# A change to a kernel

A Trainium2 kernel in raw Bass. Each change is traced through the code before it is run; then its result is given, and at the end why.

## The inputs

From the reference program:

~~~python
kernel_name = 'mk_adj_ffn_d4_adj_r2_d029d0'
~~~

The reference program's inputs, by name, type and shape:

~~~text
x: float32 [32, 256, 128]
adj: float32 [256, 256]
L0_gnn_W1: float32 [128, 128]
L0_gnn_b1: float32 [128]
L0_gnn_W2: float32 [128, 128]
L0_gnn_b2: float32 [128]
L0_ffn_gate_w: float32 [128, 8]
L0_ffn_gate_b: float32 [8]
L0_ffn_W1: float32 [8, 128, 256]
L0_ffn_b1: float32 [8, 256]
L0_ffn_W2: float32 [8, 256, 128]
L0_ffn_b2: float32 [8, 128]
L1_gnn_W1: float32 [256, 128]
L1_gnn_b1: float32 [256]
L1_gnn_g1: float32 [256]
L1_gnn_be1: float32 [256]
L1_gnn_W2: float32 [128, 256]
L1_gnn_b2: float32 [128]
L1_gnn_g2: float32 [128]
L1_gnn_be2: float32 [128]
L1_ffn_W_gat: float32 [128, 16]
L1_ffn_att_src: float32 [4, 4]
L1_ffn_att_dst: float32 [4, 4]
L1_ffn_b_gat: float32 [16]
L1_ffn_ln_gamma: float32 [16]
L1_ffn_ln_beta: float32 [16]
L1_ffn_W1: float32 [4, 128, 256]
L1_ffn_b1: float32 [4, 256]
L1_ffn_W2: float32 [4, 256, 128]
L1_ffn_b2: float32 [4, 128]
L1_ffn_edge_index: int32 [2, 524288]
L2_gnn_Wg0: float32 [128, 128]
L2_gnn_bg0: float32 [128]
L2_gnn_Wg1: float32 [128, 128]
L2_gnn_bg1: float32 [128]
L2_gnn_Wih: float32 [4, 512, 128]
L2_gnn_Whh: float32 [4, 512, 128]
L2_gnn_bih: float32 [4, 512]
L2_gnn_bhh: float32 [4, 512]
L2_ffn_router_w1: float32 [128, 64]
L2_ffn_router_b1: float32 [64]
L2_ffn_router_w2: float32 [64, 6]
L2_ffn_router_b2: float32 [6]
L2_ffn_expert_w1: float32 [6, 128, 128]
L2_ffn_expert_b1: float32 [6, 128]
L2_ffn_expert_w2: float32 [6, 128, 128]
L2_ffn_expert_b2: float32 [6, 128]
L2_ffn_expert_w3: float32 [6, 128, 128]
L2_ffn_expert_b3: float32 [6, 128]
L3_gnn_W_lin: float32 [128, 128]
L3_gnn_W_val: float32 [128, 128]
L3_gnn_a: float32 [4, 32]
L3_gnn_W_out: float32 [128, 128]
L3_gnn_src: int32 [256]
L3_gnn_dst: int32 [256]
L3_ffn_Wg: float32 [128, 8]
L3_ffn_bg: float32 [8]
L3_ffn_bias: float32 [8]
L3_ffn_W1: float32 [8, 128, 256]
L3_ffn_b1: float32 [8, 256]
L3_ffn_W2: float32 [8, 256, 128]
L3_ffn_b2: float32 [8, 128]
~~~

## The kernel

This version passes the check below. Parts that the changes do not touch are left out, as marked.

~~~python
from contextlib import ExitStack
import numpy as np
import concourse.bass as bass
from concourse import mybir
P = 128
B, N, D = 32, 256, 128
HALF = N // P
TOK = B * N
T = TOK // P
GRP = 4
NG = T // GRP
COLS = GRP * P
# ... lines 13 to 15 left out
I32 = mybir.dt.int32
# ... lines 17 to 21 left out
    def __init__(self, eng, sem, start=0):
        self.eng, self.sem, self.start, self.n = eng, sem, start, 0
# ... lines 24 to 26 left out
    def free(self, ins):
        self.n += 1
        ins.then_inc(self.sem, 1)
class Scope:
    def __init__(self, nc, tag):
        self.nc, self.tag, self.ctx = nc, tag, ExitStack()
# ... lines 33 to 36 left out
    def sb(self, name, shape, dt=F32):
        return self.ctx.enter_context(self.nc.sbuf_tensor(f"{self.tag}_{name}", shape, dt))
    def ps(self, name, shape, dt=F32):
        return self.ctx.enter_context(self.nc.psum_tensor(f"{self.tag}_{name}", shape, dt))
    def sem(self, name):
        return self.nc.alloc_semaphore(name=f"{self.tag}_{name}")
    def sems(self, *names):
        return [self.sem(n) for n in names]
# ... lines 45 to 60 left out
        (zeroed, made, loaded) = c.sems("zeroed", "made", "loaded")
        with nc.Block() as block:
            @block.sync
            def _(sp):
                sp.dma_start(g.adj[:, :, :], adj.rearrange("(h p) n -> p h n", p=P)).then_inc(loaded, 16)
                sp.wait_ge(loaded, 16)
# ... lines 67 to 97 left out
            def _(sp):
                dst = out.rearrange("b (h p) d -> p (b h) d", p=P)
                sp.dma_start(dst[:, 0:T // 2, :], g.x[:, 0:T // 2, :]).then_inc(stored, 16)
                sp.dma_start(dst[:, T // 2:T, :], g.x[:, T // 2:T, :]).then_inc(stored, 16)
                sp.wait_ge(stored, 32)
BLOCK = 16
# ... lines 104 to 107 left out
        self.width, self.block = width, P // width
# ... lines 109 to 147 left out
        stats_done, aggr_done, std_done, dve_step, norm_ready, dve_xn, act_xn, transposed, copied, loaded = s.sems(
            "stats_done", "aggr_done", "std_done", "dve_step", "norm_ready", "dve_xn", "act_xn", "transposed", "copied", "loaded")
# ... lines 150 to 158 left out
                def _(sp):
                    if route is not None:
                        sp.dma_start(*route.score, allow_slow_non_contiguous=True).then_inc(score_in, 16)
                    if deep:
                        sp.dma_start(*route.hidden[:2], allow_slow_non_contiguous=True).then_inc(hidden_in, 16)
                    for dst, src in loads:
                        sp.dma_start(dst, src, allow_slow_non_contiguous=True).then_inc(loaded, 16)
                    sp.wait_ge(loaded, 16 * len(loads))
            if route is not None:
                @block.gpsimd
                def _(pool):
                    nc.gpsimd.memset(padded[:, :], 0.0).then_inc(cleared, 1)
                    pool.wait_ge(cleared, 1)
                    pool.wait_ge(score_in, 16)
                    for t in range(route.block):
                        at = t * (P + route.width)
                        nc.gpsimd.tensor_copy(padded[:, at:at + route.E], route.score[0]).then_inc(padded_done, 1)
# ... lines 176 to 284 left out
    for sel, m, src in ((sel1, m1, l), (sel2, m2, tmp)):
# ... lines 286 to 296 left out
def gates(nc, g, tag, E, kind, b2, logits=None, score_bias=None, scores=None, choice=None):
# ... lines 298 to 312 left out
        (dve_step, exp_in, exp_out, gate_ready, spread_mm, spread_done, gt_mm, gt_copied, bias_mm, bias_added) = s.sems(
            "dve_step", "exp_in", "exp_out", "gate_ready", "spread_mm", "spread_done", "gt_mm", "gt_copied", "bias_mm", "bias_added")
# ... lines 315 to 388 left out
        py = s.ps("py", [P, 2, GRP, P])
# ... lines 390 to 416 left out
            def _(act):
                act.sem_inc(h_ready, 4)
                with act.Fori(0, NG) as i:
                    for e in range(E):
                        act.wait_ge(y_ready, i * E + e + 1)
                        for c in range(CH):
                            n = e * CH + c
                            act.wait_ge(up_ready, i * UPS + n + 1)
                            nc.scalar.activation(h[:, e % 2, c, :], pu[:, n % 4, :], func,
                                                 bias=b1[:, n:n + 1]).then_inc(h_ready, 1)
# ... lines 427 to 472 left out
        both = s.sb("both", [P, E, SPARSE])
# ... lines 474 to 478 left out
        base = s.sb("base", [P, E])
# ... lines 480 to 487 left out
        py = s.ps("py", [P, 2, GRP, P])
# ... lines 489 to 772 left out
def load_experts(nc, g, s, tag, W1, b1, W2, b2):
    E, _, H = W1.shape
# ... lines 775 to 790 left out
            def _(sp):
                for dst, src in pairs:
                    sp.dma_start(dst, src, allow_slow_non_contiguous=True).then_inc(loaded, 16)
                sp.wait_ge(loaded, 16 * len(pairs))
# ... lines 795 to 800 left out
        py = s.ps("py", [P, 2, GRP, P])
# ... lines 802 to 875 left out
            def _(pe):
                for n, (dst, src) in enumerate(jobs):
                    if n >= 2:
                        pe.wait_ge(copied, n - 1)
                    q, p = dst.shape
                    nc.tensor.transpose(tp[0:q, n % 2, 0:p], src, g.ident[0:p, 0:p]).then_inc(turned, 1)
            @block.scalar
            def _(act):
                for n, (dst, src) in enumerate(jobs):
                    act.wait_ge(turned, n + 1)
                    q, p = dst.shape
                    nc.scalar.activation(dst, tp[0:q, n % 2, 0:p], ACT.Copy).then_inc(copied, 1)
def aggregate_T(nc, g, tag, src, M, outT, func):
    with Scope(nc, tag) as s:
        acc = s.ps("acc", [P, 4, COLS])
# ... lines 891 to 893 left out
            def _(pe):
                for i in range(NG):
                    if i >= 4:
                        pe.wait_ge(moved, i - 3)
                    for b in range(2):
                        for h in range(HALF):
                            last = nc.tensor.matmul(acc[:, i % 4, bass.ts(b, N)], src[:, i * GRP + 2 * b + h, :],
                                                    M[:, h, :], start=(h == 0), stop=(h == HALF - 1))
                    last.then_inc(summed, 1)
            @block.scalar
            def _(act):
                with act.Fori(0, NG // 4) as quad:
                    for j in range(4):
                        i = quad * 4 + j
                        act.wait_ge(summed, i + 1)
                        nc.scalar.activation(outT[:, bass.ds(quad * (4 * COLS) + j * COLS, COLS)], acc[:, j, :],
                                             func).then_inc(moved, 1)
def linear_T(nc, g, tag, ins, W, outs, func, bias, stats=None):
    K, M = len(ins), len(outs)
    with Scope(nc, tag) as s:
        acc = s.ps("acc", [P, 4, COLS])
        done, moved = s.sems("done", "moved")
        per = 4 // M
        counted = s.sem("counted")
        with nc.Block() as block:
            if stats is not None:
                @block.vector
                def _(dve):
                    for i in range(NG):
                        for m in range(M):
                            dve.wait_ge(moved, 4 + i * M + m + 1)
                            nc.vector.bn_stats(stats[:, m, i, :], outs[m][:, bass.ts(i, COLS)]).then_inc(counted, 1)
                    dve.wait_ge(counted, M * NG)
            @block.tensor
            def _(pe):
                pe.sem_inc(moved, 4)
                with pe.Fori(0, NG // per) as turn:
                    for j in range(per):
                        cols = bass.ds(turn * (per * COLS) + j * COLS, COLS)
                        for m in range(M):
                            pe.wait_ge(moved, turn * 4 + j * M + m + 1)
                            for k in range(K):
                                last = nc.tensor.matmul(acc[:, j * M + m, :], W[k][:, bass.ts(m, P)], ins[k][:, cols],
                                                        start=(k == 0), stop=(k == K - 1))
                            last.then_inc(done, 1)
            @block.scalar
            def _(act):
                with act.Fori(0, NG // per) as turn:
                    for j in range(per):
                        cols = bass.ds(turn * (per * COLS) + j * COLS, COLS)
                        for m in range(M):
                            act.wait_ge(done, turn * 4 + j * M + m + 1)
                            nc.scalar.activation(outs[m][:, cols], acc[:, j * M + m, :], func,
                                                 bias=bias[:, m:m + 1]).then_inc(moved, 1)
def to_tokens(nc, g, tag, inT, W, bias, dst, add=False):
    with Scope(nc, tag) as s:
        acc = s.ps("acc", [P, 4, GRP, P])
        done, moved = s.sems("done", "moved")
        with nc.Block() as block:
            @block.tensor
            def _(pe):
                for i in range(NG):
                    if i >= 4:
                        pe.wait_ge(moved, i - 3)
                    for k in range(GRP):
                        cols = bass.ts(i * GRP + k, P)
# ... lines 960 to 977 left out
def aggregate_into_x(nc, g, tag, src, M):
    with Scope(nc, tag) as s:
        acc = s.ps("acc", [P, 2, HALF, GRP, P])
# ... lines 981 to 985 left out
            def _(pe):
                for i in range(B // GRP):
                    if i >= 2:
                        pe.wait_ge(added, i - 1)
                    for nh in range(HALF):
                        for h in range(HALF):
                            last = nc.tensor.matmul(acc[:, i % 2, nh, :, :], M[:, h, bass.ts(nh, P)],
                                                    srcv[:, bass.ts(i, GRP), h, :], start=(h == 0), stop=(h == HALF - 1))
                    last.then_inc(done, 1)
# ... lines 995 to 1010 left out
def batch_norm(nc, g, tag, chunks, gamma, beta, func, stats, W=None, outs=None, bias=None, out_stats=None):
    M = len(chunks)
    with Scope(nc, tag) as s:
# ... lines 1014 to 1017 left out
        acc = s.ps("acc", [P, 4, COLS])
        aggr_done, std_done, dve_step, affine_ready, applied, done, moved, counted = s.sems(
            "aggr_done", "std_done", "dve_step", "affine_ready", "applied", "done", "moved", "counted")
        with nc.Block() as block:
            @block.vector
            def _(dve):
# ... lines 1024 to 1041 left out
                else:
                    for i in range(NG):
                        dve.wait_ge(done, i + 1)
                        out = g.x[:, bass.ts(i, GRP), :]
                        nc.vector.tensor_tensor(out, out, acc[:, i % 4, :].rearrange("p (k d) -> p k d", k=GRP), ALU.add).then_inc(moved, 1)
            @block.scalar
            def _(act):
                act.wait_ge(aggr_done, M)
                nc.scalar.activation(std[:, :], mv[:, :, 1], ACT.Sqrt, bias=g.eps5[:, :]).then_inc(std_done, 1)
                act.wait_ge(affine_ready, 1)
                for i in range(NG):
                    for m in range(M):
                        y = chunks[m][:, bass.ts(i, COLS)]
                        nc.scalar.activation(y, y, func, bias=sh[:, m:m + 1], scale=sc[:, m:m + 1]).then_inc(applied, 1)
# ... lines 1056 to 1087 left out
        dve_step, deg_done, root_done, diag_done, row_done = s.sems("dve_step", "deg_done", "root_done", "diag_done", "row_done")
# ... lines 1089 to 1110 left out
            def _(act):
                act.wait_ge(deg_done, 1)
                nc.scalar.activation(dinv[:, :], dinv[:, :], ACT.Sqrt).then_inc(root_done, 1)
            @block.tensor
            def _(pe):
                pe.wait_ge(diag_done, HALF)
                for h in range(HALF):
                    last = nc.tensor.matmul(drow[:, bass.ts(h, P)], g.ones[:, :], tmp[:, h, 0:P], start=True, stop=True)
                last.then_inc(row_done, 1)
def lstm_skips(nc, g, tag, hT, WihT, WhhT, bias):
    MAXW = B * (N // 2)
    with Scope(nc, tag) as s:
# ... lines 1123 to 1129 left out
        acc = s.ps("acc", [P, 2, 4, COLS])
        gates_mm, gates_act, cell_done, tanh_done, state_done, dve_step, xs_done = s.sems(
            "gates_mm", "gates_act", "cell_done", "tanh_done", "state_done", "dve_step", "xs_done")
# ... lines 1133 to 1165 left out
            def _(pool):
                for m, n in enumerate(apart):
                    p, st, b0, bb = work[n]
                    pool.wait_ge(state_done, last_writer(n) + 1)
                    if m >= XB:
                        pool.wait_ge(gates_mm, apart[m - XB] + 1)
                    nc.gpsimd.tensor_copy(wide(xs[:, m % XB, :], n).rearrange("p (b w) -> p b w", b=bb),
                                          nodes(n, st)).then_inc(xs_done, 1)
# ... lines 1174 to 1240 left out
def sum_bias(nc, tag, a, b):
    with Scope(nc, tag) as s:
        summed = s.sem("summed")
        with nc.Block() as block:
            @block.vector
            def _(dve):
                nc.vector.tensor_tensor(a, a, b, ALU.add).then_inc(summed, 1)
def lstm_weights(nc, g, s, w, n):
# ... lines 1249 to 1257 left out
    ]
# ... lines 1259 to 1264 stand in the diff
SUB = 8
SHIFT_ROOM = 70.0
def leaky(nc, link, out, z, slope=0.2):
    link(nc.vector.scalar_tensor_tensor(out, z, slope, z, ALU.mult, ALU.max))
KEY_BASE = 0x20000000
FEW = 2
LISTED = 320
DEEP = 5
# ... lines 1273 to 1276 left out
def edge_tables(nc, g, s):
    C = g.edges.shape[1] // P
# ... lines 1279 to 1281 left out
    t.C, t.CH = C, C // W
    t.L1, t.L2, t.H1 = t.CH * LIVE, LISTED, t.CH * SEEN
    t.R = C + t.L1 + t.L2
    g.pos = s.sb("e_pos", [P, t.L2], I32)
    g.pair = s.sb("e_pair", [P, t.L2, 2], I32)
# ... lines 1287 to 1292 stand in the diff
SLICE = 1024
STARTS = 8
def edge_work(nc, t, s):
    C, L1, L2, H1 = t.C, t.L1, t.L2, t.H1
    t.rest = s.sb("rest", [P, t.R])
    t.seen = s.sb("seen", [P, C])
    t.rest_i, t.seen_i = t.rest[:, :].bitcast(I32), t.seen[:, :].bitcast(I32)
    t.hl = s.sb("hl", [P, H1])
    t.tops = s.sb("tops", [P, 2, C // SLICE + 1])
    t.loaded = s.sem("loaded")
class EdgeLists:
# ... lines 1304 to 1308 left out
        self.hi = k.sb("hi", [P, SLICE], I32)
# ... lines 1310 to 1324 left out
        self.base = k.sb("base", [P, L2])
# ... lines 1326 to 1330 left out
        self.link = None
        self.credit = 0.0
        self.num_at = None
    def constants(self, pool):
        nc, t = self.nc, self.t
        nc.gpsimd.iota(self.col[:, :, :], [[0, SLICE // t.W], [1, t.W]], base=1, channel_multiplier=0,
                       allow_small_or_imprecise_dtypes=True).then_inc(self.made, 1)
# ... lines 1338 to 1342 left out
        nc.gpsimd.affine_select(out=self.tril[:, :], in_=self.tril[:, :], compare_op=ALU.is_gt, fill=0.0, base=0,
                                pattern=[[1, P]], channel_multiplier=-1).then_inc(self.made, 1)
        nc.gpsimd.iota(self.spare[:, :], [[P, t.L2]], base=T * ROOM, channel_multiplier=1,
                       allow_small_or_imprecise_dtypes=True).then_inc(self.made, 1)
    def loads(self, sp):
        g, t = self.g, self.t
        sp.dma_start(t.rest_i[:, 0:t.C], g.edges[0, :].rearrange("(p c) -> p c", p=P)).then_inc(t.loaded, 16)
        sp.dma_start(t.seen_i, g.edges[1, :].rearrange("(p c) -> p c", p=P)).then_inc(t.loaded, 16)
        src = self.x_in.rearrange("b (h p) d -> p (b h) d", p=P)
        sp.dma_start(g.x[:, 0:T // 2, :], src[:, 0:T // 2, :]).then_inc(g.x_loaded, 16)
        sp.dma_start(g.x[:, T // 2:T, :], src[:, T // 2:T, :]).then_inc(g.x_loaded, 16)
    def stores(self, sp):
# ... lines 1355 to 1360 left out
        sp.dma_start(g.rest, self.t.rest_i).then_inc(self.kept, 16)
# ... lines 1362 to 1364 left out
    def lane_starts(self, pe):
        pe.wait_ge(self.made, 3)
# ... lines 1367 to 1369 left out
        self.link = Chain(dve, self.step)
# ... lines 1371 to 1384 left out
        nc, link = self.nc, self.link
# ... lines 1386 to 1402 left out
    def program(self, dve):
        nc, g, t, link, step = self.nc, self.g, self.t, self.link, self.step
        tt, ts, stt = nc.vector.tensor_tensor, nc.vector.tensor_scalar, nc.vector.scalar_tensor_tensor
        C, L1, L2, R = t.C, t.L1, t.L2, t.R
        LAST = TOK - 1
        rest, rest_i, seen, seen_i = t.rest, t.rest_i, t.seen, t.seen_i
        near, live, hi = self.near[:, :], self.live[:, :], self.hi[:, :]
        dve.wait_ge(t.loaded, 32)
        dve.wait_ge(self.made, 1)
        col = self.col[:, :, :].rearrange("p a b -> p (a b)")
        for c in range(C // SLICE):
            cols = slice(c * SLICE, (c + 1) * SLICE)
# ... lines 1415 to 1489 left out
        dve.wait_ge(self.made, 3)
# ... lines 1491 to 1503 left out
        link.free(nc.vector.tensor_reduce(t.tops[:, 0, 2:3], rest[:, C:R], AX.X, ALU.max))
        yield 1.2
        yield from self.collect(dve, t.hl, t.seen[:, :], t.CH, t.SEEN, 0.2)
        for c in range(2):
            half = slice(c * C // 2, (c + 1) * C // 2)
# ... lines 1509 to 1522 stand in the diff
        rep = k.sb("rep", [P, P, TURN], BF16)
        ohl = k.sb("ohl", [P, 2, P, TURN], BF16)
        ohh = k.sb("ohh", [P, 2, T, TURN], BF16)
        zeros = k.sb("zeros", [P, T], BF16)
# ... lines 1527 to 1535 stand in the diff
                               allow_small_or_imprecise_dtypes=True).then_inc(made, 1)
                nc.gpsimd.memset(zeros[:, :], 0.0).then_inc(made, 1)
                pool.wait_ge(top_done, 1)
                nc.gpsimd.partition_all_reduce(topall[:, :], top[:, :], P, bass.bass_isa.ReduceOp.max).then_inc(topall_done, 1)
            @block.vector
            def _(dve):
                ts = nc.vector.tensor_scalar
# ... lines 1543 to 1568 stand in the diff
                link(ts(trips_i[:, :], top[:, 1:2], float(C // (2 * TURN) - 1), 1.0, ALU.mult, ALU.add))
                dve.sem_inc(rest_ready, 1)
# ... lines 1571 to 1577 stand in the diff
                dve.wait_ge(hist_done, 1)
                nc.vector.tensor_copy(g.counts[:, :], hist[:, 0:T])
            @block.tensor
# ... lines 1581 to 1595 stand in the diff
                with pe.Fori(0, trips) as i:
                    for j in range(2):
                        pe.wait_ge(rest_ready, i * 2 + j + 2)
                        count(j).then_inc(rest_used, 1)
                nc.tensor.matmul(hist[:, 0:T], rep[:, :, 0], zeros[:, :], start=False, stop=True).then_inc(hist_done, 1)
def scatter_edge(nc, g, pool, j):
    group, sem = j // 8, g.scattered[j // 8 % 4]
    if j % 8 == 0 and group >= 4:
        pool.wait_ge(sem, 128 * (group // 4))
    nc.gpsimd.indirect_dma_start(
        out=g.sorted, out_offset=bass.IndirectOffsetOnAxis(ap=g.pos[:, j:j + 1].bitcast(U32), axis=0),
        in_=g.pair[:, j, :], in_offset=None).then_inc(sem, 16)
def gat_scores(nc, g, tag, ph, att_src, att_dst, b_gat, ln_g, ln_b, scores, lstm):
    LAST = TOK - 1
    TURN = 2 * FEW
    R = g.rest.shape[1]
    table_s = nc.dram_tensor(f"{tag}_table_s", [TOK + 1, ROWS], F32, kind="Internal").ap()
    table_d = nc.dram_tensor(f"{tag}_table_d", [TOK, 2 * HEADS], F32, kind="Internal").ap()
    wide = [P, T, HEADS]
    full = [P, T, HEADS, EXP]
    with Scope(nc, tag) as s:
        rows = s.sb("rows", [P, T, ROWS])
        drows = s.sb("drows", [P, T, 2 * HEADS])
        wself = s.sb("wself", [P, T, HEADS])
        wlast = s.sb("wlast", [P, T, HEADS])
# ... lines 1621 to 1630 stand in the diff
            top = n.sb("top", [P, HEADS])
            topall = n.sb("topall", [P, HEADS])
            z = n.sb("z", [P, T, HEADS])
# ... lines 1634 to 1639 stand in the diff
            (nothing_done,) = n.sems("nothing_done")
            with nc.Block() as block:
                @block.sync
                def _(sp):
# ... lines 1644 to 1649 stand in the diff
                                 g.sorted[0:T * ROOM, :].rearrange("(t p c) w -> p t (c w)", p=P, c=DEEP)).then_inc(slots_loaded, 16)
                    sp.wait_ge(nothing_done, 2)
# ... lines 1652 to 1656 left out
                    sp.dma_start(last_row[:, :], table_s[LAST, :].partition_broadcast(P)).then_inc(last_loaded, 16)
                @block.gpsimd
# ... lines 1659 to 1664 stand in the diff
                def _(dve):
                    link = Chain(dve, dve_step)
# ... lines 1667 to 1675 left out
                    dve.sem_inc(top_done, 1)
                    link(nc.vector.tensor_tensor(z[:, :, :], rows[:, :, 0:HEADS], drows[:, :, 0:HEADS], ALU.add))
                    leaky(nc, link, z[:, :, :], z[:, :, :])
                    dve.wait_ge(topall_done, 1)
# ... lines 1680 to 1682 left out
                    link(nc.vector.scalar_tensor_tensor(drows[:, :, HEADS:], z2[:, :, :], -SHIFT_ROOM, z[:, :, :],
                                                        ALU.add, ALU.max))
# ... lines 1685 to 1690 stand in the diff
                    leaky(nc, link, z2[:, :, :], z2[:, :, :])
                    link(nc.vector.tensor_tensor(wlast[:, :, :], z2[:, :, :], drows[:, :, HEADS:], ALU.subtract))
                    dve.sem_inc(exp_in, 1)
                @block.scalar
                def _(act):
                    for k, w in enumerate((wself, wlast)):
                        act.wait_ge(exp_in, k + 1)
                        nc.scalar.activation(w[:, :, :], w[:, :, :], ACT.Exp).then_inc(exp_out, 1)
        with Scope(nc, tag + "r") as k:
            word = k.sb("word", [P, 2, 3, FEW], I32)
            low = k.sb("low", [P, 2, FEW])
            high = k.sb("high", [P, 2, FEW])
# ... lines 1703 to 1708 left out
            ohl = k.sb("ohl", [P, 2, P])
            ohh = k.sb("ohh", [P, 2, T])
            prod = k.sb("prod", [P, 2, ROWS, T])
            zeros = k.sb("zeros", [P, COLS])
            acc = k.ps("acc", [P, 3 * COLS])
            (marks, dve_step, zeros_done, idx_ready, exp_in, exp_out, hot_ready, hot_used, sums_done, loop_step) = k.sems(
# ... lines 1715 to 1717 left out
            with nc.Block() as block:
                @block.vector
                def _(dve):
# ... lines 1721 to 1734 left out
                    with dve.Fori(0, turns) as i:
                        link = Chain(dve, loop_step, i * STEPS)
                        for j in range(2):
# ... lines 1738 to 1757 left out
                            indices(j, bass.ds((i + 1) * TURN + j * FEW, FEW)).then_inc(idx_ready, 1)
                            for c in range(FEW):
                                b = c % 2
                                dve.wait_ge(hot_used, i * TURN + j * FEW + c + 1)
# ... lines 1762 to 1765 left out
                                nc.vector.tensor_tensor(prod[:, b, :, :],
                                                        ohh[:, b, :].unsqueeze(1).to_broadcast([P, ROWS, T]),
                                                        msg[:, j, c, :].unsqueeze(2).to_broadcast([P, ROWS, T]),
                                                        ALU.mult).then_inc(hot_ready, 1)
# ... lines 1770 to 1773 left out
                def _(pool):
                    turns = load(pool)
                    with pool.Fori(0, turns) as i:
                        for j in range(2):
                            pool.wait_ge(idx_ready, i * 2 + j + 1)
                            pool.sem_inc(marks, 1)
                            for c in range(FEW):
                                for out, table, idx, sem in ((rs, table_s, sidx, sources[j]), (rd, table_d, didx, targets[j])):
# ... lines 1782 to 1784 left out
                                    ).then_inc(sem, 16)
                @block.scalar
                def _(act):
                    turns = load(act)
                    with act.Fori(0, turns) as i:
                        for j in range(2):
                            act.wait_ge(exp_in, i * 2 + j + 1)
                            nc.scalar.activation(ex[:, j, :, :], ex[:, j, :, :], ACT.Exp).then_inc(exp_out, 1)
                @block.tensor
                def _(pe):
# ... lines 1795 to 1798 left out
                    pe.sem_inc(hot_used, 2)
                    turns = load(pe)
                    with pe.Fori(0, turns) as i:
                        for c in range(TURN):
                            pe.wait_ge(hot_ready, i * TURN + c + 1)
                            for c0, c1 in banks:
                                last = nc.tensor.matmul(acc[:, c0 * T:c1 * T], ohl[:, c % 2, :],
                                                        prod[:, c % 2, c0:c1, :].rearrange("p c t -> p (c t)"),
                                                        start=False, stop=False)
                            last.then_inc(hot_used, 1)
# ... lines 1809 to 1814 stand in the diff
            rs = k.sb("rs", [P, RB, DEEP, ROWS])
            ident16 = k.sb("ident16", [P, P], BF16)
            hot16 = k.sb("hot16", [P, 2, DEEP, P], BF16)
            hot = k.sb("hot", [P, HB, DEEP, P])
            hotT = k.sb("hotT", [P, 2, DEEP, P])
# ... lines 1820 to 1828 stand in the diff
            gathered = k.sems("gathered0", "gathered1", "gathered2", "gathered3")
# ... lines 1830 to 1836 stand in the diff
                    pool.wait_ge(slots_loaded, 16)
                    for t in range(T):
# ... lines 1839 to 1841 left out
                        for c in range(DEEP):
# ... lines 1843 to 1847 left out
                def _(dve):
                    tt = nc.vector.tensor_tensor
                    link = Chain(dve, dve_step)
                    dve.wait_ge(slots_loaded, 16)
                    nc.vector.tensor_copy(ident16[:, :], g.ident[:, :]).then_inc(ident_done, 1)
                    def one_hot(t):
                        if t >= HB:
                            dve.wait_ge(acc_done, t - HB + 1)
                            dve.wait_ge(hot16_set, t - HB + 1)
                        for c in range(DEEP):
# ... lines 1858 to 1863 stand in the diff
                        b = t % 2
                        dve.wait_ge(aims_done, t + 1)
                        dve.wait_ge(gathered[t % RB], 16 * DEEP * (t // RB + 1))
# ... lines 1867 to 1869 left out
                        link(nc.vector.tensor_scalar(by[:, 0, :, :], z[:, b, :, :], 0.2, None, ALU.mult))
                        link(tt(z[:, b, :, :], z[:, b, :, :], by[:, 0, :, :], ALU.max))
# ... lines 1872 to 1881 stand in the diff
                        mine = sums[:, PER * k3:PER * k3 + n, :]
                        tt(mine, mine, acc[:, k3, 0:n * ROWS].rearrange("p (t c) -> p t c", c=ROWS), ALU.add)
                @block.scalar
                def _(act):
# ... lines 1886 to 1892 left out
                    def narrow(t):
# ... lines 1894 to 1897 left out
                        nc.scalar.activation(hot16[:, b, :, :], hot[:, t % HB, :, :], ACT.Copy).then_inc(hot16_set, 1)
# ... lines 1899 to 1914 left out
                def _(pe):
                    def turn(t):
# ... lines 1917 to 1920 left out
                        for c in range(DEEP):
                            last = nc.tensor.transpose(turned[b][:, bass.ts(c, P)], hot16[:, b, c, :], ident16[:, :])
                        last.then_inc(turned_done, 1)
                    def targets(t):
# ... lines 1925 to 1927 left out
                            pe.wait_ge(z_set, t - 1)
# ... lines 1929 to 1934 stand in the diff
                    targets(0)
                    for t in range(T):
                        if t + 2 < T:
# ... lines 1938 to 1949 stand in the diff
            t4 = f.sb("t4", [P, T, HEADS, EXP])
# ... lines 1951 to 1957 left out
                def _(sp):
                    for k, src_v in enumerate((b_gat, ln_g, ln_b)):
                        sp.dma_start(vec[:, k, :], src_v.partition_broadcast(P)).then_inc(loaded, 16)
                @block.tensor
                def _(pe):
                    for n, (dst, src) in enumerate(lstm.turns):
                        if n >= 2:
                            pe.wait_ge(copied, n - 1)
                        nc.tensor.transpose(tp[:, n % 2, 0:P], src, g.ident[:, :]).then_inc(turned, 1)
                @block.scalar
                def _(act):
                    for n, (dst, src) in enumerate(lstm.turns):
                        act.wait_ge(turned, n + 1)
                        nc.scalar.activation(dst, tp[:, n % 2, 0:P], ACT.Copy).then_inc(copied, 1)
                    act.wait_ge(root_in, 1)
                    nc.scalar.activation(v[:, :], v[:, :], ACT.Sqrt, bias=g.eps5[:, :], scale=1.0 / HE).then_inc(root_out, 1)
# ... lines 1974 to 2010 left out
def edge_attention(nc, g, tag, W_lin, W_val, a, W_out, src, dst):
# ... lines 2012 to 2014 left out
    with Scope(nc, tag) as s:
# ... lines 2016 to 2024 left out
        both = s.sb("both", [P, HALF, E])
# ... lines 2026 to 2107 left out
                def _(act):
                    act.wait_ge(log_in, 1)
                    nc.scalar.activation(lg[:, :], lg[:, :], ACT.Ln, bias=eps8[:, :]).then_inc(log_out, 1)
# ... lines 2111 to 2122 left out
        with Scope(nc, tag + "m") as k:
# ... lines 2124 to 2128 left out
            low = k.sb("low", [P, 1])
            exT = k.sb("exT", [P, EC, BH])
            ps = k.ps("ps", [P, B, EC, HEADS])
# ... lines 2132 to 2135 left out
             loop_step) = k.sems("dve_step", "leaky_done", "dots_done", "sc_done", "turned", "exp_in", "exp_out",
# ... lines 2137 to 2169 left out
                def _(act):
                    act.wait_ge(exp_in, 1)
                    nc.scalar.activation(ex[:, :], ex[:, :], ACT.Exp).then_inc(exp_out, 1)
# ... lines 2173 to 2208 left out
        dve_step, deg_done, root_done, diag_done, row_done = s.sems("dve_step", "deg_done", "root_done", "diag_done", "row_done")
# ... lines 2210 to 2240 left out
            def _(act):
                act.wait_ge(deg_done, 1)
                nc.scalar.activation(dinv[:, :], dinv[:, :], ACT.Sqrt).then_inc(root_done, 1)
            @block.tensor
            def _(pe):
                pe.wait_ge(diag_done, HALF)
                for h in range(HALF):
                    last = nc.tensor.matmul(drow[:, bass.ts(h, P)], g.ones[:, :], tmp[:, h, 0:P], start=True, stop=True)
                last.then_inc(row_done, 1)
STEP_ROOM, STRIP_ROOM = (1.0, 1.4), 2.6
LOADING = 6
def tridiagonalise(nc, g, tag, Bm, As, VV, dL, eL, lists):
# ... lines 2253 to 2255 left out
    with Scope(nc, tag) as s:
# ... lines 2257 to 2266 left out
        base = s.sb("base", [P, HALF])
# ... lines 2268 to 2312 left out
            def _(sp):
                lists.loads(sp)
                lists.stores(sp)
                sp.wait_ge(g.x_loaded, 32)
# ... lines 2317 to 2546 left out
def apply_reflections(nc, g, tag, VV, X):
    SQUARINGS = 7
    with Scope(nc, tag) as s:
# ... lines 2550 to 2552 left out
        R = s.sb("R", [P, HALF, P])
        low = s.sb("low", [P, P])
# ... lines 2555 to 2563 left out
        mm_done, dve_step, low_done, ready = s.sems("mm_done", "dve_step", "low_done", "ready")
        with nc.Block() as block:
            @block.gpsimd
            def _(pool):
                nc.gpsimd.affine_select(out=low[:, :], in_=g.ones[:, :], compare_op=ALU.is_gt, fill=0.0, base=0,
                                        pattern=[[-1, P]], channel_multiplier=1).then_inc(low_done, 1)
# ... lines 2570 to 2652 left out
        (dve_step,) = s.sems("dve_step")
# ... lines 2654 to 2668 left out
def eigenvalues(nc, g, tag, dL, eL, lam):
    H = P // 2
    PER = N // H
    W = PER * POINTS
    M = N // 2
# ... lines 2674 to 2704 left out
        ps = s.sb("ps", [P, W])
# ... lines 2706 to 2718 left out
         under_set, total_done) = s.sems("dve_step", "kk_done", "coeffs_set", "shifts_set", "scaled", "rows", "a_rows", "signed",
# ... lines 2720 to 2904 left out
        hot = s.sb("hot", [P, HALF, N])
# ... lines 2906 to 2926 left out
        last = s.sb("last", [P, PAIRS])
# ... lines 2928 to 2939 left out
         norm_out) = s.sems("dve_step", "pivot_step", "squares", "ne2_set", "nl_set", "filled", "top_in", "top_out", "rte_in",
# ... lines 2941 to 2958 left out
            def _(pe):
                pe.wait_ge(top_in, 1)
                nc.tensor.matmul(psum_top[:, :], g.ones[:, :], top[:, :], start=True, stop=True).then_inc(top_out, 1)
# ... lines 2962 to 3177 left out
        mm_done, copied, dve_step = s.sems("mm_done", "copied", "dve_step")
# ... lines 3179 to 3445 left out
~~~

## The check

Each version is built for the chip and then run in the instruction-level simulator with its race detector on. The run must end, and the outputs must be finite and agree with the reference within bounds. A version can fail by a data race, a semaphore race, a deadlock, NaN or inf, wrong values, a read of memory that it has not written, or a refusal by the build. The simulator fills memory that was never written with NaN and refuses most reads of bytes that still belong to an earlier tile. The race detector takes semaphore waits and drains, with what follows from them, as order. Queue order serves between TensorE's matmuls and transposes, except in the row-tile case below; on another engine it does not order a compute instruction's write after an earlier compute instruction's read, whatever the distance. It also counts as data races, when nothing orders them, two engines on one PSUM bank and 32-partition quadrant, reads included; two matmuls from different row tiles of one tiling mode into one bank and quadrant; and two Pool instructions in which different Q7 cores both read or both write the same 16 partitions, the cores being counted from each operand's start partition. A wait on an engine's compute instruction covers its earlier compute instructions. Most reads of SBUF or PSUM bytes last written under another tensor's name are refused, padding included.

## Change 1, to the kernel above

~~~diff
--- before.py
+++ after.py
@@ -1259,6 +1259,7 @@
     lstm.turns = [(dst[:, a, bass.ts(k, P)], raw[:, m, a, k, :])
                   for m, dst in enumerate((lstm.WihT, lstm.WhhT)) for a in range(NP) for k in range(K)]
     return loads
+COUNT, COUNTS = 12, 128
 HEADS, EXP = 4, 4
 HE = HEADS * EXP
 ROWS = HE + HEADS
@@ -1287,6 +1288,7 @@
     g.counts = s.sb("e_counts", [P, T])
     g.rest_turns = s.sb("e_rest_turns", [P, 1], I32)
     g.sorted = nc.dram_tensor("e_sorted", [T * ROOM + t.L2 * P, 2], I32, kind="Internal").ap()
+    g.hits = nc.dram_tensor("e_hits", [P, t.H1], F32, kind="Internal").ap()
     g.rest = nc.dram_tensor("e_rest", [P, t.R], I32, kind="Internal").ap()
     g.scattered = s.sems("e_scattered0", "e_scattered1", "e_scattered2", "e_scattered3")
     return t
@@ -1509,14 +1511,19 @@
             link.free(nc.vector.tensor_reduce(t.tops[:, 1, c:c + 1], seen[:, half], AX.X, ALU.max))
             yield 2.2
         dve.wait_ge(step, link.n)
+def edge_numbers(nc, low, high, src, hi, hj, link):
+    ts = nc.vector.tensor_scalar
+    link(ts(hi, src, -1.0, None, ALU.add))
+    link.free(ts(hj, hi, 7, P - 1, ALU.logical_shift_right, ALU.bitwise_and))
+    link.free(ts(hi, hi, 14, None, ALU.logical_shift_right))
+    link.eng.wait_ge(link.sem, link.start + link.n)
+    link.free(nc.vector.tensor_copy(low, hj))
+    link.free(nc.vector.tensor_copy(high, hi))
+    link.eng.wait_ge(link.sem, link.start + link.n)
 def edge_counts(nc, g, t):
-    C, H1 = t.C, t.H1
+    C = t.C
     TURN = 2 * SUB
     with Scope(nc, "egl") as k:
-        hi = k.sb("hi", [P, H1], I32)
-        hj = k.sb("hj", [P, H1], I32)
-        low = k.sb("low", [P, H1], BF16)
-        high = k.sb("high", [P, H1], BF16)
         top = k.sb("top", [P, 2])
         topall = k.sb("topall", [P, 2])
         trips_i = k.sb("trips_i", [P, 1], I32)
@@ -1527,9 +1534,13 @@
         rl_i = k.sb("rl_i", [P, 2, 2 * TURN], I32)
         rl = k.sb("rl", [P, 2, 2 * TURN], BF16)
         hist = k.ps("hist", [P, 512])
-        (dve_step, made, top_done, topall_done, hot_ready, hot_used, rest_ready, rest_used, rest_step, hist_done) = k.sems(
-            "dve_step", "made", "top_done", "topall_done", "hot_ready", "hot_used", "rest_ready", "rest_used", "rest_step", "hist_done")
+        (dve_step, made, top_done, topall_done, rest_ready, rest_used, rest_step, hist_done, hits_kept) = k.sems(
+            "dve_step", "made", "top_done", "topall_done", "rest_ready", "rest_used", "rest_step", "hist_done", "hits_kept")
         with nc.Block() as block:
+            @block.sync
+            def _(sp):
+                sp.dma_start(g.hits, t.hl[:, :]).then_inc(hits_kept, 16)
+                sp.wait_ge(hits_kept, 16)
             @block.gpsimd
             def _(pool):
                 nc.gpsimd.iota(rep[:, :, :], [[1, P], [0, TURN]], base=0, channel_multiplier=0,
@@ -1543,26 +1554,11 @@
                 link = Chain(dve, dve_step)
                 nc.vector.tensor_reduce(top[:, 0:1], t.tops[:, 0, 0:3], AX.X, ALU.max)
                 nc.vector.tensor_reduce(top[:, 1:2], t.tops[:, 1, 0:2], AX.X, ALU.max).then_inc(top_done, 1)
-                def numbers(low, high, src, hi, hj, link):
-                    link(ts(hi, src, -1.0, None, ALU.add))
-                    link.free(ts(hj, hi, 7, P - 1, ALU.logical_shift_right, ALU.bitwise_and))
-                    link.free(ts(hi, hi, 14, None, ALU.logical_shift_right))
-                    link.eng.wait_ge(link.sem, link.start + link.n)
-                    link.free(nc.vector.tensor_copy(low, hj))
-                    link.free(nc.vector.tensor_copy(high, hi))
-                    link.eng.wait_ge(link.sem, link.start + link.n)
-                numbers(low[:, :], high[:, :], t.hl[:, :], hi[:, :], hj[:, :], link)
                 def hot(j, low, high, ready):
                     nc.vector.tensor_tensor(ohl[:, j, :, :], rep[:, :, :], low.unsqueeze(1).to_broadcast([P, P, TURN]), ALU.is_equal)
                     nc.vector.tensor_tensor(ohh[:, j, :, :], rep[:, 0:T, :], high.unsqueeze(1).to_broadcast([P, T, TURN]),
                                             ALU.is_equal).then_inc(ready, 1)
                 dve.wait_ge(made, 2)
-                with dve.Fori(0, H1 // (2 * TURN)) as i:
-                    for j in range(2):
-                        dve.wait_ge(hot_used, i * 2 + j + 1)
-                        cols = bass.ds(i * (2 * TURN) + j * TURN, TURN)
-                        hot(j, low[:, cols], high[:, cols], hot_ready)
-                dve.wait_ge(hot_used, H1 // TURN + 2)
                 dve.wait_ge(topall_done, 1)
                 link(ts(top[:, :], topall[:, :], 0.0, None, ALU.is_gt))
                 link(ts(g.rest_turns[:, :], top[:, 0:1], float(t.R // (2 * FEW) - 1), 1.0, ALU.mult, ALU.add))
@@ -1571,7 +1567,8 @@
                 trips = dve.value_load(trips_i[0:1, 0:1], min_val=1, max_val=C // (2 * TURN))
                 with dve.Fori(0, trips) as i:
                     inner = Chain(dve, rest_step, i * 5)
-                    numbers(rl[:, 0, :], rl[:, 1, :], t.seen[:, bass.ds(i * (2 * TURN), 2 * TURN)], rl_i[:, 0, :], rl_i[:, 1, :], inner)
+                    edge_numbers(nc, rl[:, 0, :], rl[:, 1, :], t.seen[:, bass.ds(i * (2 * TURN), 2 * TURN)], rl_i[:, 0, :], rl_i[:, 1, :],
+                                 inner)
                     for j in range(2):
                         dve.wait_ge(rest_used, i * 2 + j + 1)
                         hot(j, rl[:, 0, bass.ts(j, TURN)], rl[:, 1, bass.ts(j, TURN)], rest_ready)
@@ -1581,15 +1578,10 @@
             def _(pe):
                 pe.wait_ge(made, 2)
                 nc.tensor.matmul(hist[:, 0:T], rep[:, :, 0], zeros[:, :], start=True, stop=False)
-                pe.sem_inc(hot_used, 2)
                 def count(j):
                     for c in range(TURN):
                         last = nc.tensor.matmul(hist[:, 0:T], ohl[:, j, :, c], ohh[:, j, :, c], start=False, stop=False)
                     return last
-                with pe.Fori(0, H1 // (2 * TURN)) as i:
-                    for j in range(2):
-                        pe.wait_ge(hot_ready, i * 2 + j + 1)
-                        count(j).then_inc(hot_used, 1)
                 pe.wait_ge(rest_ready, 1)
                 trips = pe.value_load(trips_i[0:1, 0:1], min_val=1, max_val=C // (2 * TURN))
                 pe.sem_inc(rest_used, 2)
@@ -1621,10 +1613,14 @@
         last_row = s.sb("last_row", [P, ROWS])
         counts = g.counts
         turns_i = g.rest_turns
-        rest = s.sb("rest", [P, R + TURN], I32)
         slots = s.sb("slots", [P, T, DEEP, 2], I32)
         sums = s.sb("sums", [P, T, ROWS])
+        lanes = s.sb("lanes", [P, P, COUNT], BF16)
+        low16 = s.sb("low16", [P, COUNTS * COUNT], BF16)
+        high16 = s.sb("high16", [P, COUNTS * COUNT], BF16)
         rest_loaded, slots_loaded = s.sems("rest_loaded", "slots_loaded")
+        held = Scope(nc, tag + "h")
+        rest = held.sb("rest", [P, R + TURN], I32)
         with Scope(nc, tag + "n") as n:
             asrc = n.sb("asrc", [P, HE])
             adst = n.sb("adst", [P, HE])
@@ -1634,6 +1630,9 @@
             z2 = n.sb("z2", [P, T, HEADS])
             prod = n.sb("prod", [P, T, HEADS, EXP])
             nothing = n.sb("nothing", [P, ROWS])
+            hits = n.sb("hits", [P, COUNTS * COUNT])
+            hit_i = n.sb("hit_i", [P, 2, COUNTS * COUNT], I32)
+            hits_loaded = n.sem("hits_loaded")
             (loaded, dve_step, top_done, topall_done, rows_done, stored, last_loaded, exp_in,
              exp_out) = n.sems("loaded", "dve_step", "top_done", "topall_done", "rows_done", "stored",
                                "last_loaded", "exp_in", "exp_out")
@@ -1644,6 +1643,7 @@
                     sp.dma_start(asrc[:, :], att_src.rearrange("h e -> (h e)").partition_broadcast(P)).then_inc(loaded, 16)
                     sp.dma_start(adst[:, :], att_dst.rearrange("h e -> (h e)").partition_broadcast(P)).then_inc(loaded, 16)
                     sp.dma_start(rest[:, 0:R], g.rest).then_inc(rest_loaded, 16)
+                    sp.dma_start(hits[:, :], g.hits).then_inc(hits_loaded, 16)
                     for sem in g.scattered:
                         sp.wait_ge(sem, 16 * LISTED // 4)
                     sp.dma_start(slots[:, :, :, :].rearrange("p t c w -> p t (c w)"),
@@ -1659,6 +1659,8 @@
                 def _(pool):
                     nc.gpsimd.memset(nothing[:, 0:HEADS], -BIG).then_inc(nothing_done, 1)
                     nc.gpsimd.memset(nothing[:, HEADS:], 0.0).then_inc(nothing_done, 1)
+                    nc.gpsimd.iota(lanes[:, :, :], [[1, P], [0, COUNT]], base=0, channel_multiplier=0,
+                                   allow_small_or_imprecise_dtypes=True)
                     pool.wait_ge(top_done, 1)
                     nc.gpsimd.partition_all_reduce(topall[:, :], top[:, :], P, bass.bass_isa.ReduceOp.max).then_inc(topall_done, 1)
                 @block.vector
@@ -1685,6 +1687,8 @@
                     dve.sem_inc(rows_done, 2)
                     link(nc.vector.tensor_tensor(wself[:, :, :], z[:, :, :], drows[:, :, HEADS:], ALU.subtract))
                     dve.sem_inc(exp_in, 1)
+                    dve.wait_ge(hits_loaded, 16)
+                    edge_numbers(nc, low16[:, :], high16[:, :], hits[:, :], hit_i[:, 0, :], hit_i[:, 1, :], link)
                     dve.wait_ge(last_loaded, 16)
                     link(nc.vector.tensor_tensor(z2[:, :, :], drows[:, :, 0:HEADS],
                                                  last_row[:, 0:HEADS].unsqueeze(1).to_broadcast(wide), ALU.add))
@@ -1809,6 +1813,7 @@
                     for c0, c1 in banks:
                         nc.tensor.matmul(acc[:, c0 * T:c1 * T], g.ident[:, :], zeros[:, 0:(c1 - c0) * T],
                                          start=False, stop=True).then_inc(sums_done, 1)
+        held.ctx.close()
         with Scope(nc, tag + "s") as k:
             PER = 24
             RB, HB = 4, 4
@@ -1820,9 +1825,14 @@
             z = k.sb("z", [P, 2, DEEP, HEADS])
             msg = k.sb("msg", [P, 2, DEEP, ROWS])
             turned = [k.ps(f"turned{b}", [P, 1024], BF16) for b in range(2)]
-            aims = [k.ps(f"aims{b}", [P, 512]) for b in range(2)]
+            small = k.ps("small", [P, 512])
+            aims = [small[:, b * 64:b * 64 + DEEP * 2 * HEADS].rearrange("p (c w) -> p c w", c=DEEP) for b in range(2)]
+            by = small[:, 128:128 + 2 * DEEP * HEADS].rearrange("p (k c h) -> p k c h", k=2, c=DEEP)
             acc = k.ps("acc", [P, 3, 512])
-            by = k.ps("by", [P, 2, DEEP, HEADS])
+            hist = k.ps("hist", [P, 512])
+            ohl = k.sb("ohl", [P, 2, P, COUNT], BF16)
+            ohh = k.sb("ohh", [P, 2, T, COUNT], BF16)
+            count_set, counted = k.sems("count_set", "counted")
             (dve_step, ident_done, hot16_set, hot_set, turned_done, hotT_set, aims_done, z_set, w_set, msg_set, acc_done) = k.sems(
                 "dve_step", "ident_done", "hot16_set", "hot_set", "turned_done", "hotT_set", "aims_done", "z_set", "w_set", "msg_set",
                 "acc_done")
@@ -1830,7 +1840,7 @@
             lows = slots[:, :, :, 1].bitcast(F32)
             pack = [P, DEEP, P]
             def aim(b):
-                return aims[b][:, 0:DEEP * 2 * HEADS].rearrange("p (c w) -> p c w", c=DEEP)
+                return aims[b]
             with nc.Block() as block:
                 @block.gpsimd
                 def _(pool):
@@ -1858,6 +1868,13 @@
                             last = nc.vector.tensor_scalar(hot[:, t % HB, c, :], g.fidx[:, 0:P], lows[:, t, c:c + 1], None,
                                                            ALU.is_equal)
                         last.then_inc(hot_set, 1)
+                    def count_rows(n):
+                        if n >= 2:
+                            dve.wait_ge(counted, n - 1)
+                        cols = bass.ts(n, COUNT)
+                        tt(ohl[:, n % 2, :, :], lanes[:, :, :], low16[:, cols].unsqueeze(1).to_broadcast([P, P, COUNT]), ALU.is_equal)
+                        tt(ohh[:, n % 2, :, :], lanes[:, 0:T, :], high16[:, cols].unsqueeze(1).to_broadcast([P, T, COUNT]),
+                           ALU.is_equal).then_inc(count_set, 1)
                     for t in range(HB - 1):
                         one_hot(t)
                     for t in range(T):
@@ -1872,10 +1889,14 @@
                         tt(z[:, b, :, :], z[:, b, :, :], aim(b)[:, :, HEADS:], ALU.subtract).then_inc(z_set, 1)
                         if t + HB - 1 < T:
                             one_hot(t + HB - 1)
+                        count_rows(2 * t)
                         dve.wait_ge(w_set, t + 1)
                         tt(msg[:, b, :, 0:HE].rearrange("p c (h e) -> p c h e", h=HEADS),
                            rs[:, t % RB, :, HEADS:].rearrange("p c (h e) -> p c h e", h=HEADS),
                            by[:, 1, :, :].unsqueeze(3).to_broadcast([P, DEEP, HEADS, EXP]), ALU.mult).then_inc(msg_set, 1)
+                        count_rows(2 * t + 1)
+                    dve.wait_ge(counted, COUNTS)
+                    tt(g.counts[:, :], g.counts[:, :], hist[:, 0:T], ALU.add)
                     dve.wait_ge(acc_done, T)
                     for k3 in range(3):
                         n = min(PER, T - PER * k3)
@@ -1929,6 +1950,12 @@
                         for c in range(DEEP):
                             last = nc.tensor.matmul(aim(b)[:, c, :], hotT[:, b, c, :], drows[:, t, :], start=True, stop=True)
                         last.then_inc(aims_done, 1)
+                    def count(n):
+                        pe.wait_ge(count_set, n + 1)
+                        for c in range(COUNT):
+                            last = nc.tensor.matmul(hist[:, 0:T], ohl[:, n % 2, :, c], ohh[:, n % 2, :, c],
+                                                    start=(n == 0 and c == 0), stop=(n == COUNTS - 1 and c == COUNT - 1))
+                        last.then_inc(counted, 1)
                     pe.wait_ge(ident_done, 1)
                     turn(0)
                     turn(1)
@@ -1938,12 +1965,16 @@
                             turn(t + 2)
                         if t + 1 < T:
                             targets(t + 1)
+                        if t > 0:
+                            count(2 * t - 1)
+                        count(2 * t)
                         pe.wait_ge(msg_set, t + 1)
                         at = (t % PER) * ROWS
                         for c in range(DEEP):
                             last = nc.tensor.matmul(acc[:, t // PER, at:at + ROWS], hot[:, t % HB, c, :], msg[:, t % 2, c, :],
                                                     start=(c == 0), stop=(c == DEEP - 1))
                         last.then_inc(acc_done, 1)
+                    count(COUNTS - 1)
         with Scope(nc, tag + "f") as f:
             num = f.sb("num", [P, T, HEADS, EXP])
             den = f.sb("den", [P, T, HEADS])
~~~

### Trace

1. The hunks, in order.
- Constants `COUNT, COUNTS = 12, 128`.
- New DRAM tensor `g.hits`, `[P, t.H1]` fp32.
- `numbers` is lifted out as `edge_numbers`; `edge_counts` loses `hi`, `hj`, `low`, `high`.
- `hot_ready` and `hot_used` go, `hits_kept` comes; SP stores `t.hl` to `g.hits`.
- The DVE loop over `H1` goes, with both `hot_used` waits.
- The rest loop calls `edge_numbers`.
- The PE loop over `H1` goes, with `pe.sem_inc(hot_used, 2)`.
- `gat_scores` gains `lanes`, `low16`, `high16`; `rest` moves to scope `held`.
- Scope "n" gains `hits`, `hit_i`, `hits_loaded`; SP loads `hits`; Pool fills `lanes`; DVE runs `edge_numbers` on `hits`.
- `held.ctx.close()` follows scope "r".
- Scope "s": `aims[0]`, `aims[1]` and `by` become slices of one PSUM tensor `small`; new `hist`, `ohl`, `ohh`, `count_set`, `counted`.
- DVE gains `count_rows` and a final add into `g.counts`; PE gains `count`.

2. Removed blocks in `edge_counts`. The waits between engines that go are the DVE's on `hot_used` and the PE's on `hot_ready`. Does the first `hot` still have free buffers? `ohl` and `ohh` now have no earlier user. The first `hot` waits `rest_used >= 1`, given by `pe.sem_inc(rest_used, 2)` after `rest_ready >= 1`, which the DVE raises before its loop. The rewrite of `top` stays behind `dve.wait_ge(topall_done, 1)`. The zeroing matmul keeps `start=True` ahead of the counts in PE queue order. Nothing is left uncovered.

3. `g.hits`. SP stores it and waits `hits_kept >= 16`; the load stands in a later block, and the DVE reads `hits` after `dve.wait_ge(hits_loaded, 16)`. The load needs `H1 = 128 * 12 = 1536`. The values of `t.CH` and `SEEN` are left out, so the match cannot be checked.

4. `edge_numbers` in scope "n". The `Chain` has `start` 0, so the waits on `link.start + link.n` count only its own increments. Is `hi` overwritten under a read? `link.free(ts(hj, hi, ...))` reads `hi` and `link.free(ts(hi, hi, 14, ...))` writes it with no wait between. The text is moved unchanged and only the operands are new; the printed lines give no closing wait, so this stays as a minor open point that could only add a data race. `low16` and `high16` are written here under their own names, and the last wait of the function covers both copies.

5. `lanes`. The `iota` carries no increment. Its Pool neighbours touch `nothing`, `top` and `topall`, other bytes. Its first reader is `count_rows`, two blocks later on the DVE, and the DVE's wait on `topall_done`, raised by Pool's later `partition_all_reduce`, covers the `iota`. Values 0 to 127 are exact in bf16.

6. `held`. It allocates after the last printed `s.sb` call, and scopes "n" and "r" open and close inside it, so release is last-in first-out. The readers of `rest` are left out. The SBUF total cannot be formed.

7. PSUM space in scope "s". Each `turned` is 1024 × 2 B = one bank, so 2; `small` 1; `acc` 3; `hist` 1. That is 7 of 8 banks, against 8 before. Inside `small`, `aims[0]` is columns 0 to 39, `aims[1]` 64 to 103, `by` 128 to 167. The columns are disjoint, but 512 fp32 is one 2 KiB bank, and all three span 128 partitions. The final add has one PSUM input, `hist`, which is legal on DVE.

8. Who touches `small`. The Trainium skill, "PSUM — Partial Sum Buffer", states that two engines on one bank and quadrant collide even at different addresses, reads included, and that guarding must go by bank. The check counts this as a data race.
- PE writes: `matmul(aim(b)[:, c, :], hotT[:, b, c, :], drows[:, t, :], ...)`, behind `pe.wait_ge(z_set, t - 1)`.
- DVE in trip t, after `dve.wait_ge(aims_done, t + 1)`: writes `by[:, 0]`, reads `by[:, 0]`, reads `aim(b)[:, :, HEADS:]` and raises `z_set`; later it reads `by[:, 1]` and raises `msg_set`.

9. Is `targets(t + 1)` ordered against DVE trip t?
- t = 0: PE runs `targets(0)`, `turn(2)`, `targets(1)`. The `z_set` value for `targets(1)` would be 0, which orders nothing. DVE waits only `aims_done >= 1`, then works in `small` while `targets(1)` may write columns 64 to 103.
- t = 10: `targets(11)` waits `z_set >= 10`, the end of the `z` work of trip 9. DVE trip 10 waits `aims_done >= 11`, not 12. `one_hot(13)` waits `acc_done >= 10` and `count_rows(20)` waits `counted >= 19`; both are raised in PE trip 9, ahead of `targets(11)`. So neither the `z` work nor the `msg` read of `by[:, 1]` in trip 10 follows `targets(11)`. In the other direction, `pe.wait_ge(msg_set, 11)` stands after `targets(11)`, and so do the `count_set` waits of that trip.
- t = 62: `targets(63)` waits `z_set >= 62` and meets DVE trip 62 the same way. Trip 63 has no further `targets`.
The `z_set` wait was built for two separate banks: it frees `aims[b]` from two trips back and lets the other buffer be read meanwhile. The ACT program and three lines of `targets` are left out; an order through them would have to place `targets(t + 1)` strictly between DVE's `z` work and its `msg` read, and no printed line does so. The two engines share the bank unordered from trip 0.

10. Written-bits. Each `targets` matmul has `start=True, stop=True`; it clears bits over the bank but not data, so `by` and the other `aims` keep their values. `hist` has its own bank and starts only at `n == 0 and c == 0`. The arithmetic is unaffected.

11. Can the counting deadlock? `count_rows(0)` and `count_rows(1)` have no wait. `count(0)` needs `count_set >= 1`, raised before `msg` in DVE trip 0. `count_rows(2)` needs `counted >= 1`, from `count(0)`. `count_rows(3)` needs `counted >= 2`, from `count(1)` in PE trip 1, after `turn(3)` and `targets(2)`; these need `one_hot(3)` and `z_set >= 1`, both from DVE trip 0. In trip 63 PE runs `count(125)` and `count(126)`, then `count(127)` after the loop; `counted` reaches 128 = 2T, meeting `dve.wait_ge(counted, COUNTS)`. No cycle forms among the printed waits.

12. Slots of `ohl` and `ohh`. `count_rows(n)` rewrites slot `n % 2` after `counted >= n - 1`, the end of `count(n - 2)`. `count_set` sits on the second `tt`, and a wait on it covers the first. The last columns are 1524 to 1535, inside 1536. `g.counts` is complete only after scope "s"; its readers are left out.

13. Weighing. The build has room in PSUM and the new operands are legal; the SBUF total and the size of `H1` remain unseen risks. The edge-count path is ordered and free of cycles. The fault that follows from printed lines is the shared bank `small`: `targets(1)` on PE against DVE's accesses to `aim(0)` and `by` in trip 0, repeated through trip 62, missing an order on every schedule. The run is expected to stop on a PSUM bank conflict in scope "s".

Verdict before the run: it fails with a data race (chance of passing: 7 in 100).

### Result

The version failed with a data race.

~~~text
PsumBankConflict: PSUM bank conflict (core 0): DVE READ(l1f_gas_small) and the earlier PE WRITE(l1f_gas_small) both use PSUM bank 2, partitions 0-31, and nothing orders them: the earlier instruction is PE instruction #3992 and engine DVE is only synchronized with PE instructions through #3982.
Prior Instruction I-43866 :  PE Matmult out=[dt.float32@l1f_gas_small_set+96:[[512, 128], [1, 8]]] in=[dt.float32@l1f_ga_drows_set+8:[[512, 128], [1, 8]], dt.float32@l1f_gas_hotT_set+1152:[[1280, 128], [1, 128]]] start_tensor_calc=True stop_tensor_calc=True tile_size=(128, 128) tile_position=(0, 0)  update:S[l1f_gas_aims_done]++1
Current Instruction I-41620 : DVE TensorTensor wait:S[l1f_gas_gathered0]>=80 out=[dt.float32@l1f_gas_z_set:[[40, 128], [1, 20]]] in=[dt.float32@l1f_gas_rs_set:[[400, 128], [20, 5], [1, 4]], dt.float32@l1f_gas_small_set:[[512, 128], [8, 5], [1, 4]]] op=AluOpType.add  update:S[l1f_gas_dve_step]++1
~~~

## Trying a fix

Step 9 found this at t = 0. The PE write at `l1f_gas_small_set+96` is chunk 4 of `targets(1)`; the DVE read of `l1f_gas_small_set` behind `gathered0>=80` is `aim(0)` in trip 0. The buffers need separate banks; moving `by` to SBUF frees the bank.

~~~diff
--- before.py
+++ after.py
@@ -1826,7 +1826,6 @@
             msg = k.sb("msg", [P, 2, DEEP, ROWS])
             turned = [k.ps(f"turned{b}", [P, 1024], BF16) for b in range(2)]
-            small = k.ps("small", [P, 512])
-            aims = [small[:, b * 64:b * 64 + DEEP * 2 * HEADS].rearrange("p (c w) -> p c w", c=DEEP) for b in range(2)]
-            by = small[:, 128:128 + 2 * DEEP * HEADS].rearrange("p (k c h) -> p k c h", k=2, c=DEEP)
+            aims = [k.ps(f"aims{b}", [P, 512])[:, 0:DEEP * 2 * HEADS].rearrange("p (c w) -> p c w", c=DEEP) for b in range(2)]
+            by = k.sb("by", [P, 2, DEEP, HEADS])
             acc = k.ps("acc", [P, 3, 512])
             hist = k.ps("hist", [P, 512])
~~~

Two banks for `aims` restore the layout that the `z_set` wait was built for, and `by` leaves PSUM altogether. Banks: `turned` 2, `aims` 2, `acc` 3, `hist` 1, all 8. `by` adds 160 bytes per partition to an SBUF total that cannot be formed, though `held` is closed by then. The counting after trip 0's first read has not yet been exercised, and the readers of `g.counts` are left out. A pass is likely. Chance of passing: 86 in 100.

The patched version passed the check.

The run confirms the cure: with `aims[0]` and `aims[1]` in separate banks and `by` in SBUF, the check passes (not run on a chip). No wait was added, so the overlap of `targets(t + 1)` with DVE's trip t stays. What goes is the shared bank `small`; PSUM is full at 8 banks and `by` takes 160 bytes of SBUF per partition. The pass also exercises the counting. The try's sentence that the buffers need separate banks is too strict: a wait that keeps the two engines apart on the one bank would also cure the race, but would give up the overlap. Moving `by` also rests on left-out lines, since no printed line writes `by[:, 1]`; only the pass bears that part out.

## Why change 1 failed

The rule comes from the message and from the Trainium skill, "PSUM — Partial Sum Buffer": two engines must be ordered per bank and quadrant, even at disjoint columns. The same waits passed before the change because `aims0`, `aims1` and `by` were separate PSUM tensors in separate banks. By that page, accesses that overlap in time on a chip raise `PSUM_COLLISION`: the run ends with status 1004, and the colliding reads mostly return wrong data (not run).

The trace in hindsight. The trace's forecast was right, and steps 7 to 9 decided it. One sentence of step 9 is false: an order need not place `targets(t + 1)` between DVE's `z` work and its `msg` read, since a wait for `msg_set >= t + 1` in `targets(t + 1)` would also part PE from DVE's trip t. Step 8 is incomplete: the reported add, which reads `aim(0)[:, :, 0:HEADS]`, stands in left-out lines and is not in its list; nor is the writer of `by[:, 1]`, which is left out too. Step 9 rested on the left-out ACT program and lines of `targets`; the message shows that they give no order between `targets(1)` and this read in trip 0. The doubts of steps 3 and 6 (`H1` against 1536, the SBUF total) are settled, since the patched version built and passed. It also passed with the rewrite of `hi` in step 4 and the `iota` without an increment in step 5 unchanged, so the check finds no race in either, and step 11's finding of no deadlock holds. None of this settles anything about the chip.

To carry over. When a change puts PSUM tensors that different engines use into one bank, check every wait again by bank and quadrant, reads included: waits written to let one engine use one tensor while another engine uses the other no longer keep the engines apart.
